# A change to a kernel

A Trainium2 kernel in Tile. Each change is traced through the code before it is run; then its result is given, and at the end why.

## The inputs

From the reference program:

~~~python
kernel_name = 'mk_metaformer_d2_conv_nhwc128_524ca1'
~~~

The reference program's inputs, by name, type and shape:

~~~text
x: float32 [4, 64, 64, 128]
L0_conv_w_qkv: float32 [128, 384]
L0_conv_w_out: float32 [128, 128]
L0_conv_b_out: float32 [128]
L0_ffn_W: float32 [128, 128]
L0_ffn_V: float32 [128, 128]
L0_ffn_gamma: float32 [128]
L0_ffn_beta: float32 [128]
L1_conv_in_proj_w: float32 [512, 128]
L1_conv_conv_w: float32 [256, 1, 3, 3]
L1_conv_conv_b: float32 [256]
L1_conv_x_proj_w: float32 [4, 40, 256]
L1_conv_dt_proj_w: float32 [4, 256, 8]
L1_conv_dt_proj_b: float32 [4, 256]
L1_conv_A_logs: float32 [1024, 16]
L1_conv_Ds: float32 [1024]
L1_conv_norm_g: float32 [256]
L1_conv_norm_b: float32 [256]
L1_conv_out_proj_w: float32 [128, 256]
L1_ffn_gate_w: float32 [64, 128]
L1_ffn_gate_b: float32 [64]
L1_ffn_weight1: float32 [64, 129, 512]
L1_ffn_weight2: float32 [64, 513, 128]
~~~

## The kernel

This version passes the check below. Parts that the changes do not touch are left out, as marked.

~~~python
from contextlib import ExitStack
import concourse.bass as bass
import concourse.tile as tile
from concourse import mybir
from concourse._compat import with_exitstack
from concourse.masks import make_identity
F32 = mybir.dt.float32
AF = mybir.ActivationFunctionType
ALU = mybir.AluOpType
AX = mybir.AxisListType
PSUM = bass.MemoryType.PSUM
DRAM = bass.MemoryType.DRAM
P = 128
B, HW, C = 4, 64, 128
L = HW * HW
CH = 512
NCH = L // CH
RPC = CH // HW
HEADS, DH = 4, 32
D, N, R, K = 256, 16, 8, 4
ND = D // P
NB, BLOCK = 4, 114
DT_ROWS = 0, 96
LP = -(-L // (NB * BLOCK)) * NB * BLOCK
E, HID, TOPK = 64, 512, 8
# ... lines 26 to 29 left out
def chunk(c):
    return slice(c * CH, (c + 1) * CH)
def tokens(t):
    return slice(t * P, (t + 1) * P)
# ... lines 34 to 36 left out
def layer_norm(nc, ps, work, mean_of, x, out, eps):
    n = len(x)
    mean = ps.tile([P, CH], F32, tag="mm", name="ln_mean")
# ... lines 40 to 46 left out
    var = ps.tile([P, CH], F32, tag="mm", name="ln_var")
# ... lines 48 to 50 left out
    nc.scalar.activation(sd, var, AF.Sqrt, bias=eps)
# ... lines 52 to 54 left out
def constant(nc, pool, value, name, shape=(P, 1)):
    t = pool.tile(list(shape), F32, name=name, tag=name)
    nc.vector.memset(t, value)
    return t
# ... lines 59 to 72 left out
def attention_of_small(ctx, tc, a, x1, wx, flag):
    nc = tc.nc
    cst = ctx.enter_context(tc.tile_pool(name="at_c", bufs=1))
    NJ = L // P
    KB = 3
    SB = 3
    ident = cst.tile([P, P], F32, name="ident")
    make_identity(nc, ident)
    mean_of = constant(nc, cst, 1.0 / C, "mean_of", (P, P))
    ones = constant(nc, cst, 1.0, "ones", (P, DH))
    eps6 = constant(nc, cst, 1e-6, "eps6")
    eps5 = constant(nc, cst, 1e-5, "eps5")
# ... lines 85 to 90 left out
    same_head = constant(nc, cst, 0.0, "same_head", (P, P))
# ... lines 92 to 95 left out
    def prepare(b, big, work, ps):
# ... lines 97 to 99 left out
        sums = work.tile([P, 2, NCH], F32, tag="sums", name="sums")
        for c in range(NCH):
# ... lines 102 to 105 left out
            for n, (t, w) in enumerate(((q, wq), (k, wk))):
# ... lines 107 to 114 left out
            for j in range(4):
                nc.tensor.matmul(pt[:, j, :], ln[:, tokens(j)], wv, start=True, stop=True)
# ... lines 117 to 123 left out
        for n, (t, gain, name) in enumerate(((q, 1.0, "q"), (k, 10.0, "k"))):
# ... lines 125 to 130 left out
            kept.append(d)
# ... lines 132 to 134 left out
    def groups_of(b, c, work, q, k, v):
        for t0 in range(0, NJ, KB):
            n = min(KB, NJ - t0)
            w = work.tile([P, KB, HEADS, CH], F32, tag="w", name="w", bufs=3)
            for u in range(0, n * HEADS, SB):
                yield b, c, q, k, v, t0, n, w, range(u, min(u + SB, n * HEADS))
    def attend(stream, work, ps):
        def scores(b, c, q, k, v, t0, n, w, units):
            s = ps.tile([P, SB, CH], F32, tag="s", name="s")
            for j, u in enumerate(units):
                t, i = divmod(u, HEADS)
                rows = slice(DH * i, DH * i + DH)
                nc.tensor.matmul(
                    s[:, j, :], k[rows, tokens(t0 + t)], q[rows, chunk(c)], start=True, stop=True
# ... lines 149 to 152 left out
        def weighted(av, b, c, q, k, v, t0, n, w, units):
            for u in units:
                t, i = divmod(u, HEADS)
                rows = slice(DH * i, DH * i + DH)
                nc.tensor.matmul(
                    av[rows, :],
                    v[:, t0 + t, rows],
# ... lines 160 to 163 left out
        def added(t0, n, w):
            total = work.tile([P, HEADS, CH], F32, tag="total", name="total")
            nc.vector.tensor_add(total, w[:, 0], w[:, 1])
            if n == 3:
                nc.vector.tensor_add(total, total, w[:, 2])
            return t0, n, total
        def counted(den, t0, n, total):
            for i in range(HEADS):
                nc.tensor.matmul(
                    den[DH * i : DH * i + DH, :],
                    ones,
                    total[:, i, :],
# ... lines 176 to 185 left out
        def projected(b, c, o):
# ... lines 187 to 190 left out
            nc.vector.scalar_tensor_tensor(x, s[:, 0, :], bo, x, ALU.add, ALU.add)
            nc.sync.dma_start(x1[b][:, chunk(c)], x)
        ahead = []
        def next_scores():
            group = next(stream, None)
            if group is not None:
                scores(*group)
                ahead.append(group)
        next_scores()
        next_scores()
        sums, quotient, n_groups = [], None, 0
        while ahead:
            group = ahead.pop(0)
            b, c, _, _, _, t0, n, w, units = group
# ... lines 205 to 211 left out
            if units[-1] + 1 == n * HEADS:
                sums.append(added(t0, n, w))
# ... lines 214 to 219 left out
            if quotient is not None and (n_groups == 6 or not ahead):
# ... lines 221 to 226 left out
    ):
        kept = [prepare(b, big, work, ps) for b in range(B)]
        nc.vector.tensor_mul(largest[:, 2, :], largest[:, 0, :], largest[:, 1, :])
        pt = ps.tile([P, CH], F32, tag="qk", name="bound_ps")
# ... lines 231 to 233 left out
        pt = ps.tile([P, CH], F32, tag="qk", name="bound_t_ps")
        nc.tensor.matmul(pt[0:1, :P], bound, ident, start=True, stop=True)
# ... lines 236 to 243 left out
    ):
        def load(b):
            got = []
            for name, d in zip("qkv", kept[b]):
                t = big.tile(list(d.shape), F32, tag=name, name=f"{name}_at_{b}")
                nc.sync.dma_start(t, d)
                got.append(t)
            return got
        def stream():
            ahead = load(0)
            for b in range(B):
# ... lines 255 to 257 left out
                for c in range(NCH):
                    yield from groups_of(b, c, work, *now)
# ... lines 260 to 263 left out
    ):
        for b in range(B):
            for c in range(NCH):
# ... lines 267 to 273 left out
                nc.scalar.copy(t, pt)
                nc.sync.dma_start(wx[b][:, chunk(c)], t)
@with_exitstack
def attention_of_any(ctx, tc, a, x1, wx):
    nc = tc.nc
    cst = ctx.enter_context(tc.tile_pool(name="at_c", bufs=1))
    big = ctx.enter_context(tc.tile_pool(name="at_b", bufs=2))
    work = ctx.enter_context(tc.tile_pool(name="at_w", bufs=2))
    dram = ctx.enter_context(tc.tile_pool(name="at_d", bufs=2, space=DRAM))
    ps = ctx.enter_context(tc.tile_pool(name="at_p", bufs=2, space=PSUM))
    ident = cst.tile([P, P], F32, name="ident")
    make_identity(nc, ident)
    mean_of = constant(nc, cst, 1.0 / C, "mean_of", (P, P))
    eps6 = constant(nc, cst, 1e-6, "eps6")
    eps5 = constant(nc, cst, 1e-5, "eps5")
# ... lines 289 to 294 left out
    NJ = L // P
# ... lines 296 to 302 left out
    def heads(b, p, ln):
# ... lines 304 to 308 left out
        ):
            t = big.tile([P, L], F32, tag=name, name=f"{name}_{b}_{p}")
            sums = work.tile([P, NCH], F32, tag="sums", name="sums")
            for c in range(NCH):
                pt = ps.tile([P, CH], F32, tag="mm", name="qk_ps")
# ... lines 314 to 325 left out
            got.append(t)
# ... lines 327 to 330 left out
    def values(b, p, ln):
        v = big.tile([P, NJ, 2, 2 * DH], F32, tag="v", name=f"v_{b}_{p}", bufs=1)
        nc.gpsimd.memset(v[:, :, :, DH:], 1.0)
        for g in range(NJ // 8):
            pt = ps.tile([P, 8, 2, DH], F32, tag="mm", name="v_ps")
            for j in range(8):
                nc.tensor.matmul(
                    pt[:, j, :, :],
                    ln[:, tokens(8 * g + j)],
                    wv[:, 64 * p : 64 * p + 64],
                    start=True,
                    stop=True,
                )
            nc.vector.tensor_copy(v[:, 8 * g : 8 * g + 8, :, 0:DH], pt)
        return v
    def attend(b, p, x, q, k, v):
        part = work.tile([P, 2, NJ, NCH], F32, tag="part", name="part", bufs=1)
        for t in range(NJ):
            for c in range(NCH):
                s = ps.tile([P, 2, CH], F32, tag="s", name="s_max")
                for i in range(2):
                    nc.tensor.matmul(
                        s[:, i, :],
                        q[i][:, tokens(t)],
# ... lines 355 to 358 left out
                nc.vector.reduce_max(part[:, :, t, c], s, axis=AX.X)
        top = work.tile([P, 2, NJ], F32, tag="top", name="top")
        nc.vector.tensor_reduce(top, part, AX.X, ALU.max, negate=True)
        for i in range(2):
            pt = ps.tile([P, CH], F32, tag="mm", name="top_ps")
            nc.tensor.matmul(pt[:NJ, :P], top[:, i, :], ident, start=True, stop=True)
# ... lines 365 to 372 left out
        for c in range(NCH):
            def weights(t):
                s = ps.tile([P, 2, CH], F32, tag="s", name="s")
                for i in range(2):
                    nc.tensor.matmul(
                        s[:, i, :],
                        k[:, tokens(t)],
# ... lines 380 to 407 left out
            pt = ps.tile([P, CH], F32, tag="mm", name="o_ps")
            nc.tensor.matmul(pt, wo[:, p, :], o, start=True, stop=True)
            if p == 0:
                nc.vector.scalar_tensor_tensor(
                    x[:, chunk(c)], pt, bo, x[:, chunk(c)], ALU.add, ALU.add
# ... lines 413 to 415 left out
    def finish(b, x):
        nc.sync.dma_start(x1[b], x)
        for c in range(NCH):
            ln = work.tile([P, CH], F32, tag="ln_o", name="ln_o", bufs=1)
            layer_norm(nc, ps, work, mean_of, [x[:, chunk(c)]], [ln], eps5)
            pt = ps.tile([P, CH], F32, tag="mm", name="wx_ps")
            nc.tensor.matmul(pt, w_ffn, ln, start=True, stop=True)
            t = work.tile([P, CH], F32, tag="wx_o", name="wx_o", bufs=1)
            nc.scalar.copy(t, pt)
# ... lines 425 to 429 left out
    for n, (b, p) in enumerate(units):
        now = *ahead, values(b, p, ln[b])
# ... lines 432 to 440 left out
def rnn(ctx, tc, a, x1, wx, x2):
    nc = tc.nc
    cst = ctx.enter_context(tc.tile_pool(name="rn_c", bufs=1))
    work = ctx.enter_context(tc.tile_pool(name="rn_w", bufs=2))
    ident = cst.tile([P, P], F32, name="ident")
    make_identity(nc, ident)
    vt = loaded(nc, cst, a["v_ffn"], "v_ffn")
    affine = loaded(nc, cst, a["bn"], "bn")
    eps5 = constant(nc, cst, 1e-5, "eps5")
    half = constant(nc, cst, 0.5, "half")
# ... lines 451 to 461 left out
    nc.scalar.activation(t[:, 0:1], mv[:, 1:2], AF.Sqrt, bias=eps5)
# ... lines 463 to 466 left out
    for b in range(B):
        nc.vector.tensor_scalar(
            z[:, b, :], z[:, b, :], t[:, 2:3], t[:, 4:5], ALU.mult, ALU.add
        )
    moved = cst.tile([P, B * NCH], F32, name="moved")
    with tc.tile_pool(name="rn_p", bufs=2, space=PSUM) as ps:
        pt = ps.tile([P, CH], F32, tag="one", name="guess_ps", bufs=1)
# ... lines 474 to 476 left out
        for c in range(NCH):
            for b in range(B):
                nc.scalar.activation(
# ... lines 480 to 482 left out
                    bias=guess,
                )
            for sweep in range(SWEEPS):
                for b in range(B):
# ... lines 487 to 491 left out
                    if sweep + 1 < SWEEPS:
                        nc.scalar.activation(now, s, AF.Sigmoid)
                        continue
# ... lines 495 to 510 left out
        pt = ps.tile([P, CH], F32, tag="one", name="most_ps", bufs=1)
        nc.tensor.matmul(pt[0:1, :P], most, ident, start=True, stop=True)
# ... lines 513 to 516 left out
    with tc.If(nc.values_load(flag) > 0):
        one_by_one(tc, ident, vt, z, y, x1, x2)
def one_by_one(tc, ident, vt, z, y, x1, x2):
# ... lines 520 to 523 left out
    ):
# ... lines 525 to 527 left out
        for c in range(L // steps):
            pt = ps.tile([P, steps, B], F32, tag="step", name="step")
            nc.tensor.matmul(
                pt,
                ident,
# ... lines 533 to 555 left out
def selective_scan(ctx, tc, a, x2, x3):
    dram = ctx.enter_context(tc.tile_pool(name="ss_d", bufs=1, space=DRAM))
    def stored(name):
        return [
            [dram.tile([P, ND, LP], F32, tag=f"{name}{b}{o}", name=f"{name}_{b}_{o}") for o in "rc"]
            for b in range(B)
        ]
    us, ys = stored("u"), stored("y")
    gates = [
        [dram.tile([P, ND, CH], F32, tag=f"z{b}{c}", name=f"z_{b}_{c}") for c in range(NCH)]
# ... lines 566 to 568 left out
    scans(tc, a, us, ys)
    scan_outputs(tc, a, x2, ys, gates, x3)
@with_exitstack
def scan_inputs(ctx, tc, a, x2, us, gates):
    nc = tc.nc
    cst = ctx.enter_context(tc.tile_pool(name="si_c", bufs=1))
    big = ctx.enter_context(tc.tile_pool(name="si_b", bufs=1))
    work = ctx.enter_context(tc.tile_pool(name="si_w", bufs=2))
    ps = ctx.enter_context(tc.tile_pool(name="si_p", bufs=4, space=PSUM))
    ident = cst.tile([P, P], F32, name="ident")
    make_identity(nc, ident)
    mean_c = constant(nc, cst, 1.0 / C, "mean_c", (P, P))
    eps6 = constant(nc, cst, 1e-6, "eps6")
    w_in = loaded(nc, cst, a["w_in"], "w_in")
    w_conv = loaded(nc, cst, a["w_conv"], "w_conv")
    b_conv = loaded(nc, cst, a["b_conv"], "b_conv")
    zeros = constant(nc, cst, 0.0, "zeros", (P, LP - L))
    taps = [(0, 0)] + [
        (dy, dx) for dy in (-1, 0, 1) for dx in (-1, 0, 1) if (dy, dx) != (0, 0)
    ]
    diag = cst.tile([P, ND, 9, P], F32, name="diag")
    for h in range(ND):
        for n in range(9):
            nc.vector.tensor_scalar_mul(diag[:, h, n, :], ident, w_conv[:, h, n : n + 1])
    for b in range(B):
        ln = big.tile([P, L], F32, tag="ln", name=f"ln_{b}")
        for c in range(NCH):
            x = work.tile([P, CH], F32, tag="x", name="x")
            nc.sync.dma_start(x, x2[b][:, chunk(c)])
            layer_norm(nc, ps, work, mean_c, [x], [ln[:, chunk(c)]], eps6)
        xin = big.tile([P, ND, L], F32, tag="xin", name=f"xin_{b}")
        for c in range(NCH):
            z = work.tile([P, ND, CH], F32, tag="z", name="z")
            for h in range(2 * ND):
                pt = ps.tile([P, CH], F32, tag="mm", name="in_ps")
                nc.tensor.matmul(
                    pt, w_in[:, h * P : (h + 1) * P], ln[:, chunk(c)], start=True, stop=True
                )
                if h < ND:
                    nc.vector.tensor_copy(xin[:, h, chunk(c)], pt)
                else:
                    nc.scalar.activation(z[:, h - ND, :], pt, AF.Silu)
            nc.sync.dma_start(gates[b][c], z)
        for h in range(ND):
            u = big.tile([P, L], F32, tag="u", name=f"u_{b}", bufs=2)
            image = xin[:, h, :].rearrange("p (h w) -> p h w", w=HW)
            for c in range(NCH):
                pt = ps.tile([P, RPC, HW], F32, tag="conv", name="conv_ps")
                for n, (dy, dx) in enumerate(taps):
                    top, end = max(c * RPC, -dy), min((c + 1) * RPC, HW - dy)
                    left, right = max(0, -dx), min(HW, HW - dx)
                    nc.tensor.matmul(
                        pt[:, top - c * RPC : end - c * RPC, left:right],
                        diag[:, h, 3 * (dy + 1) + dx + 1, :],
                        image[:, top + dy : end + dy, left + dx : right + dx],
                        start=n == 0,
                        stop=n == len(taps) - 1,
                    )
                nc.scalar.activation(
                    u[:, chunk(c)],
                    pt.rearrange("p h w -> p (h w)"),
                    AF.Silu,
                    bias=b_conv[:, h : h + 1],
                )
            by_columns = big.tile([P, L], F32, tag="uc", name=f"uc_{b}", bufs=2)
            nc.gpsimd.tensor_copy(
                by_columns.rearrange("p (w h) -> p w h", w=HW),
                u.rearrange("p (h w) -> p w h", w=HW),
            )
            for o, t in enumerate((u, by_columns)):
                nc.sync.dma_start(us[b][o][:, h, :L], t)
                nc.sync.dma_start(us[b][o][:, h, L:], zeros)
@with_exitstack
def scans(ctx, tc, a, us, ys):
    nc = tc.nc
    cst = ctx.enter_context(tc.tile_pool(name="sc_c", bufs=1))
    work = ctx.enter_context(tc.tile_pool(name="sc_w", bufs=2))
    dram = ctx.enter_context(tc.tile_pool(name="sc_d", bufs=4, space=DRAM))
    ps = ctx.enter_context(tc.tile_pool(name="sc_p", bufs=2, space=PSUM))
    T, W, NS, Q = BLOCK, NB * BLOCK, 4, N // 4
# ... lines 649 to 655 stand in the diff
    make_identity(nc, ident)
    ident32 = cst.tile([P, 32], F32, name="ident32")
    fold = cst.tile([P, HALF], F32, name="fold")
    for i in range(4):
        rows = slice(32 * i, 32 * i + 32)
        nc.vector.tensor_copy(ident32[rows], ident[rows, rows])
    for i in range(2):
        rows = slice(HALF * i, HALF * i + HALF)
        nc.vector.tensor_copy(fold[rows], ident[rows, rows])
    w_x = loaded(nc, cst, a["w_x"], "w_x")
    w_dt = cst.tile([P, K, P], F32, name="w_dt")
    one = cst.tile([P, 1], F32, name="one")
    nc.vector.reduce_sum(one, ident[:, R : R + 1 + DT_ROWS[1] : DT_ROWS[1]], axis=AX.X)
    for h, row in enumerate(DT_ROWS):
        nc.sync.dma_start(w_dt[row : row + R + 1], a["w_dt"][:, :, h * P : (h + 1) * P])
    ds = loaded(nc, cst, a["ds"], "ds")
    na = loaded(nc, cst, a["a_logs"], "a_logs")
    nc.scalar.activation(na, na, AF.Exp)
    nc.vector.tensor_scalar_mul(na, na, -1.0)
    skip = cst.tile([P, ND], F32, name="skip")
    nc.vector.reduce_sum(skip, ds.rearrange("p k h -> p h k"), axis=AX.X)
# ... lines 677 to 688 stand in the diff
        return bass.AP(
            ring.tensor,
            rows_ap.offset,
            [rows_ap.ap[0], [rest[1] - first, 2], [rest[0] - first, 2], [1, T]],
        )
    class Window:
        def __init__(self, b, k, w):
            self.b, self.k, self.w = b, k, w
            self.tokens = slice(w * W, w * W + W)
            self.back = k >= 2
            self.first = w == (NW - 1 if self.back else 0)
            self.blocks = list(range(NB))[:: -1 if self.back else 1]
            self.data = slice(0, T) if self.back else slice(1, 1 + T)
            self.into = T if self.back else 0
            self.outof = 0 if self.back else T
        def order(self, ap):
            return backwards(ap) if self.back else ap
    quarters = [0, 32, 64, T - 32]
    def split(of, to):
        of = of.rearrange("p (i t) -> p i t", i=NB)
        return (
            (of[:, :, :96].rearrange("p i (s t) -> p s i t", t=32), to[:, :3]),
            (of[:, :, T - 32 :], to[:, 3]),
# ... lines 712 to 727 stand in the diff
        nc.sync.dma_start(
            v.c_rows.rearrange("i n t -> n i t"),
            xd[64 : 64 + N].rearrange("n (i t) -> n i t", i=NB),
        )
        yield 1
# ... lines 733 to 799 stand in the diff
            self.c_at = nth // ND % C_RING * NB * 4 * T
        def load(self):
            if self.h:
                return
            v = self.v
            to = c_ring[:, self.c_at : self.c_at + NB * 4 * T]
            nc.sync.dma_start(
                to.rearrange("p (i t) -> p i t", i=NB),
                v.c_rows[:, 4 * self.q : 4 * self.q + 4, :]
                .rearrange("(o i) n t -> o i (n t)", o=1)
                .to_broadcast([P, NB, 4 * T]),
            )
        def decay(self, which):
            v = self.v
            for n in which:
                at = 4 * self.q + n
                nc.scalar.activation(
                    window_of(decays, slice(0, P), self, n, 1),
                    v.dt[:, self.h].rearrange("p (j i t) -> p j i t", j=2, i=2),
                    AF.Exp,
                    scale=na[:, v.k, self.h, at : at + 1],
                )
        def carry(self):
            return self.v.carry[:, self.h, self.q, :]
    class Tile:
        def __init__(self, p):
            self.p = p
            self.lanes = {}
        def add(self, g, nth):
            self.lanes[g.lane] = (g, nth, g.v.blocks[nth])
            self.back = g.v.back
        def columns(self, at=0):
            low, high = min(self.lanes), max(self.lanes)
# ... lines 833 to 838 stand in the diff
                    bank = self.db[:, SKIP + lane * LANE :][:, :LANE]
                    at = g.v.data.start + quarter
                    nc.tensor.matmul(
                        bank.rearrange("p (n t) -> p n t", n=4)[:, :, at : at + 32],
                        g.v.dtu[rows, g.h, s, :],
# ... lines 844 to 849 stand in the diff
            return of[:, columns].rearrange("p (n t) -> p n t", t=T + 1)[:, :, at]
        def slot(self, ring, shift=0):
            at = lane_of(ring, self.p, 0) + shift
            return ring[:, at : at + 2 * LANE]
        def carry_in(self, before):
            lanes = [lane for lane, (_, nth, _) in self.lanes.items() if nth]
            if lanes:
                v = self.lanes[lanes[0]][0].v
                nc.vector.tensor_copy(
                    self.edge(self.db[:, SKIP:], lanes, v.into),
                    self.edge(before.slot(states), lanes, v.outof),
                )
            for lane, (g, nth, _) in self.lanes.items():
                if nth == 0:
                    begin(g.v)
                    nc.vector.tensor_copy(
                        self.edge(self.db[:, SKIP:], [lane], g.v.into), g.carry()
                    )
        def scan(self):
            order = backwards if self.back else (lambda ap: ap)
            nc.vector.tensor_tensor_scan(
                order(self.slot(states)[:, self.columns()]),
                order(self.slot(decays, 1 if self.back else 0)[:, self.columns()]),
                order(self.db[:, self.columns(SKIP)]),
                0.0,
                ALU.mult,
                ALU.add,
            )
# ... lines 878 to 884 stand in the diff
            data = next(iter(self.lanes.values()))[0].v.data
            at = [g.c_at + i * 4 * T for _, (g, _, i) in sorted(self.lanes.items())]
            first = c_ring[:, at[0] :]
            c = bass.AP(
                c_ring.tensor,
# ... lines 890 to 902 stand in the diff
                for h in range(ND):
                    nc.tensor.matmul(
                        v.y[HALF * h : HALF * h + HALF, r, :W],
                        skips[rows, h, :],
                        v.u[rows, h, :],
                        start=True,
                        stop=False,
                    )
        for r in range(2):
            rows = slice(HALF * r, HALF * r + HALF)
            for h, g in enumerate(pair):
# ... lines 914 to 934 stand in the diff
            first, nth = len(tiles), 0
            for w in list(range(NW))[:: -1 if k >= 2 else 1]:
                v = Window(b, k, w)
                todo.append(v)
                for q in range(Q):
                    for h in range(ND):
                        g = Group(v, h, q, h, first + 2 * nth, len(groups))
                        nth += 1
                        groups.append(g)
                        tiles += [Tile(p) for p in range(len(tiles), g.start + NB)]
                        for j in range(NB):
# ... lines 946 to 952 stand in the diff
        before = todo[todo.index(v) - 1]
        if v.first:
            v.carry = work.tile([P, ND, Q, 4], F32, tag="carry", name="carry")
            nc.vector.memset(v.carry, 0.0)
# ... lines 957 to 966 stand in the diff
                made[v] = True
            return wait or 0
        def start(v):
            v.steps = project(v)
            v.wait = forward(v)
            running.append(v)
        def projections():
            for v in list(running):
                v.wait -= 1
                if v.wait <= 0:
                    v.wait = forward(v)
                if made[v]:
                    running.remove(v)
        def decay(p, which):
            g = by_start.get(p)
            if g is not None:
# ... lines 983 to 988 stand in the diff
                if g is not None and g.h == 1:
                    sum_of([by_start[g.start - 2], g], n)
        def finished(p):
# ... lines 992 to 998 stand in the diff
                tiles[p + 1].fill()
            if p in range(len(tiles)):
                tiles[p].scan()
            if p + 1 in range(len(tiles)):
                tiles[p + 1].carry_in(tiles[p] if p >= 0 else None)
# ... lines 1004 to 1015 stand in the diff
    nc = tc.nc
    cst = ctx.enter_context(tc.tile_pool(name="so_c", bufs=1))
    work = ctx.enter_context(tc.tile_pool(name="so_w", bufs=2))
    ps = ctx.enter_context(tc.tile_pool(name="so_p", bufs=3, space=PSUM))
    mean_d = constant(nc, cst, 1.0 / D, "mean_d", (P, P))
    eps5 = constant(nc, cst, 1e-5, "eps5")
    norm = loaded(nc, cst, a["norm"], "norm")
    w_out = loaded(nc, cst, a["w_out"], "w_out")
    for b in range(B):
        by_columns = work.tile([P, ND, L], F32, tag="yc", name=f"yc_{b}")
        nc.sync.dma_start(by_columns, ys[b][1][:, :, :L])
        other = by_columns.rearrange("p d (w h) -> p d h w", w=HW)
        for c in range(NCH):
            y = work.tile([P, ND, CH], F32, tag="y", name="y")
            nc.sync.dma_start(y, ys[b][0][:, :, chunk(c)])
            for h in range(ND):
                rows = y[:, h].rearrange("p (h w) -> p h w", w=HW)
                nc.vector.tensor_add(rows, rows, other[:, h, c * RPC : (c + 1) * RPC, :])
            t = work.tile([P, ND, CH], F32, tag="t", name="ln_y")
            layer_norm(
                nc, ps, work, mean_d, [y[:, h] for h in range(ND)], [t[:, h] for h in range(ND)], eps5
            )
            z = work.tile([P, ND, CH], F32, tag="z", name="z_back")
            nc.sync.dma_start(z, gates[b][c])
            for h in range(ND):
                nc.vector.tensor_scalar(
                    t[:, h, :], t[:, h, :], norm[:, 0, h : h + 1], norm[:, 1, h : h + 1],
                    ALU.mult, ALU.add,
                )
            nc.vector.tensor_mul(t, t, z)
            pt = ps.tile([P, CH], F32, tag="out", name="out_ps")
            for h in range(ND):
                nc.tensor.matmul(
                    pt, w_out[:, h, :], t[:, h, :], start=h == 0, stop=h == ND - 1
                )
            x = work.tile([P, CH], F32, tag="x", name="x_back")
            nc.sync.dma_start(x, x2[b][:, chunk(c)])
            nc.vector.tensor_add(x, x, pt)
            nc.sync.dma_start(x3[b][:, chunk(c)], x)
@with_exitstack
def experts(ctx, tc, a, x3, out):
    nc = tc.nc
    cst = ctx.enter_context(tc.tile_pool(name="ex_c", bufs=1))
    big = ctx.enter_context(tc.tile_pool(name="ex_b", bufs=1))
    work = ctx.enter_context(tc.tile_pool(name="ex_w", bufs=2))
    ps = ctx.enter_context(tc.tile_pool(name="ex_p", bufs=2, space=PSUM))
    ident = cst.tile([P, P], F32, name="ident")
    make_identity(nc, ident)
    mean_of = constant(nc, cst, 1.0 / C, "mean_of", (P, P))
    eps5 = constant(nc, cst, 1e-5, "eps5")
    w_gate = loaded(nc, cst, a["w_gate"], "w_gate")
    b_gate = loaded(nc, cst, a["b_gate"], "b_gate")
    b1 = loaded(nc, cst, a["b1"], "b1")
    b2 = loaded(nc, cst, a["b2"], "b2")
    pooled = cst.tile([P, E, B], F32, name="pooled")
    xs, chosen = [], []
    for pair in range(B // 2):
        lns = []
        logits = big.tile([P, L], F32, tag="logits", name="logits")
        for i in range(2):
            b = 2 * pair + i
            x = big.tile([P, L], F32, tag=f"x{b}", name=f"x_{b}")
            nc.sync.dma_start(x, x3[b])
            xs.append(x)
            ln = big.tile([P, L], F32, tag=f"ln{i}", name=f"ln_{b}")
            lns.append(ln)
            rows = slice(E * i, E * i + E)
            for c in range(NCH):
                layer_norm(nc, ps, work, mean_of, [x[:, chunk(c)]], [ln[:, chunk(c)]], eps5)
                pt = ps.tile([P, CH], F32, tag="mm", name="gate_ps")
                nc.tensor.matmul(pt[rows], w_gate, ln[:, chunk(c)], start=True, stop=True)
                nc.vector.tensor_scalar_add(logits[rows, chunk(c)], pt[rows], b_gate[rows])
        t = work.tile([P, 3], F32, tag="sm", name="sm")
        nc.vector.tensor_reduce(t[:, 0:1], logits, AX.X, ALU.max, negate=True)
        nc.scalar.activation(logits, logits, AF.Exp, bias=t[:, 0:1], accum_out=t[:, 1:2])
        nc.vector.reciprocal(t[:, 2:3], t[:, 1:2])
        nc.vector.tensor_scalar_mul(logits, logits, t[:, 2:3])
        top = work.tile([P, TOPK], F32, tag="top", name="top")
        nc.vector.max(top, logits)
        kept = big.tile([P, L], F32, tag=f"kept{pair}", name=f"kept_{pair}")
        nc.vector.match_replace(kept, top, logits, 0.0)
        nc.vector.tensor_sub(kept, logits, kept)
        chosen.append(kept)
        for i in range(2):
            b = 2 * pair + i
            rows = slice(E * i, E * i + E)
            acc = ps.tile([P, E], F32, tag="acc", name="pool_ps")
            for g in range(L // CH):
                pl = ps.tile([P, 4, P], F32, tag="mm", name="ln_t_ps")
                pw = ps.tile([P, 4, E], F32, tag="mw", name="kept_t_ps")
                for j in range(4):
                    nc.tensor.matmul(
                        pl[:, j, :], lns[i][:, tokens(4 * g + j)], ident, start=True, stop=True
                    )
                for j in range(4):
                    nc.tensor.matmul(
                        pw[:, j, :],
                        kept[rows, tokens(4 * g + j)],
                        ident[rows, rows],
# ... lines 1115 to 1118 left out
                nc.scalar.copy(sl, pl)
# ... lines 1120 to 1130 left out
    for e0 in range(0, E, half):
        pt = ps.tile([P, half, NHC, B], F32, tag="mm", name="h_ps")
# ... lines 1133 to 1144 left out
        part = hidden[:, e0 : e0 + half]
        bias = b1[:, e0 : e0 + half, :].rearrange("p e (n o) -> p e n o", o=1)
        nc.vector.tensor_add(part, pt, bias.to_broadcast([P, half, NHC, B]))
        nc.scalar.activation(part, part, AF.Gelu)
    pt = ps.tile([P, E, B], F32, tag="mm", name="e_ps")
# ... lines 1150 to 1165 left out
    bias = b2.rearrange("p (e o) -> p e o", o=1)
    nc.vector.tensor_add(
        outs.rearrange("p b e -> p e b"), pt, bias.to_broadcast([P, E, B])
    )
    for pair in range(B // 2):
        pt = ps.tile([P, P], F32, tag="mw", name="outs_t_ps")
        nc.tensor.matmul(
            pt,
            outs[:, 2 * pair : 2 * pair + 2, :].rearrange("p b e -> p (b e)"),
            ident,
# ... lines 1176 to 1180 left out
        for i in range(2):
            b = 2 * pair + i
            rows = slice(E * i, E * i + E)
            for c in range(NCH):
                po = ps.tile([P, CH], F32, tag="mm", name="scatter_ps")
                nc.tensor.matmul(
                    po, by_expert[rows], chosen[pair][rows, chunk(c)], start=True, stop=True
# ... lines 1188 to 1191 left out
def model(tc, a, out):
    with tc.tile_pool(name="between", bufs=1, space=DRAM) as pool:
        def images(name):
            return [
                pool.tile([P, L], F32, tag=f"{name}{b}", name=f"{name}_{b}") for b in range(B)
# ... lines 1197 to 1202 left out
def laid_out(i):
# ... lines 1204 to 1207 left out
    def each_head(w):
        pair = heads_of(w)
        out = np.zeros((C, 2, 2, P), w.dtype)
# ... lines 1211 to 1213 left out
    def apart(w):
        out = np.zeros((K, P, D), w.dtype)
        out[:, 32 : 32 + N], out[:, 64 : 64 + N] = w[:, R : R + N], w[:, R + N :]
        for row in DT_ROWS:
            out[:, row : row + R] = w[:, :R]
        return out
    def turned(w):
        return w.reshape(*w.shape[:-1], 2, 2, P // 2).swapaxes(-3, -2).reshape(*w.shape)
# ... lines 1222 to 1225 left out
    arrays = {
        "x": i["x"].reshape(B * L, C).T,
# ... lines 1228 to 1235 left out
        "w_ffn": i["L0_ffn_W"].T,
        "v_ffn": i["L0_ffn_V"].T,
        "bn": np.stack([i["L0_ffn_gamma"], i["L0_ffn_beta"]], axis=1),
        "w_in": np.concatenate([ip[:D].T, turned(ip[D:].T)], axis=1),
        "w_conv": cw.reshape(ND, P, 9).transpose(1, 0, 2),
        "b_conv": i["L1_conv_conv_b"].reshape(ND, P).T,
        "w_x": apart(i["L1_conv_x_proj_w"]).reshape(K, P, ND, P).transpose(3, 2, 0, 1),
        "w_dt": np.concatenate(
            [i["L1_conv_dt_proj_w"].transpose(2, 0, 1), i["L1_conv_dt_proj_b"][None]], axis=0
        ),
        "a_logs": i["L1_conv_A_logs"].reshape(K, ND, P, N).transpose(2, 0, 1, 3),
        "ds": i["L1_conv_Ds"].reshape(K, ND, P).transpose(2, 0, 1),
        "norm": turned(np.stack([i["L1_conv_norm_g"], i["L1_conv_norm_b"]]))
        .reshape(2, ND, P)
        .transpose(2, 0, 1),
        "w_out": turned(i["L1_conv_out_proj_w"]).reshape(C, ND, P).transpose(2, 1, 0),
        "w_gate": i["L1_ffn_gate_w"].T,
# ... lines 1253 to 1256 left out
        "b2": w2[:, HID, :].T,
    }
    return {k: np.ascontiguousarray(v) for k, v in arrays.items()}
def kernel(**inputs):
# ... lines 1261 to 1274 left out
    return np.ascontiguousarray(got.T).reshape(B, HW, HW, C)
~~~

## The check

Each version is built for the chip and then run in the instruction-level simulator with its race detector on. The run must end, and the outputs must be finite and agree with the reference within bounds. A version can fail by a data race, a semaphore race, a deadlock, NaN or inf, wrong values, a read of memory that it has not written, or a refusal by the build. The simulator fills memory that was never written with NaN and refuses most reads of bytes that still belong to an earlier tile. Tile gives a tile its slot at its first write; tiles of one tag take their slots in the order in which the code first writes them, while other ready work may be reordered; a deadlock over slots is found when the kernel is built.

## Change 1, to the kernel above

~~~diff
--- before.py
+++ after.py
@@ -649,7 +649,8 @@
     NW = LP // W
     HALF = P // 2
     LANE = 4 * (T + 1)
-    RING, H_RING, C_RING = 8, 14, 3
+    RINGS = 8, 4, 14
+    C_RING = 3
     LEAD = 4
     SKIP = CH - LANE
     ident = cst.tile([P, P], F32, name="ident")
@@ -677,12 +678,15 @@
     skips = cst.tile([P, ND, HALF], F32, name="skips")
     for h in range(ND):
         nc.vector.tensor_scalar_mul(skips[:, h], fold, skip[:, h : h + 1])
-    decays = cst.tile([P, RING * 2 * LANE + 1], F32, name="decays")
+    decays = cst.tile([P, RINGS[0] * 2 * LANE + 1], F32, name="decays")
     nc.vector.memset(decays, 0.0)
-    states = cst.tile([P, H_RING * 2 * LANE], F32, name="states")
+    states = cst.tile([P, RINGS[1] * 2 * LANE], F32, name="states")
+    products = cst.tile([P, RINGS[2] * 2 * LANE], F32, name="products")
+    slots = {id(ring): n for ring, n in zip((decays, states, products), RINGS)}
+    zeros = constant(nc, cst, 0.0, "zeros", (P, P))
     c_ring = cst.tile([P, C_RING * NB * 4 * T], F32, name="c_ring")
     def lane_of(ring, p, lane):
-        return (2 * (p % (RING if ring is decays else H_RING)) + lane) * LANE
+        return (2 * (p % slots[id(ring)]) + lane) * LANE
     def window_of(ring, rows, g, n, at):
         first, *rest = (lane_of(ring, g.start + i, g.lane) for i in g.v.blocks)
         rows_ap = ring[rows, first + n * (T + 1) + at :]
@@ -712,16 +716,16 @@
         )
     def project(v):
         k = v.k
-        yield 2
+        yield 1
         v.u = work.tile([P, ND, W], F32, tag="u", name="u", bufs=3)
         nc.sync.dma_start(v.u, us[v.b][k % 2][:, :, v.tokens])
-        yield 3
+        yield 2
         x_ps = ps.tile([P, CH], F32, tag="mm0", name="x_ps", bufs=1)
         for h in range(ND):
             nc.tensor.matmul(
                 x_ps[:, :W], w_x[:, h, k, :], v.u[:, h, :], start=h == 0, stop=h == ND - 1
             )
-        yield 2
+            yield 1
         xd = work.tile([P, W], F32, tag="xd", name="xd", bufs=1)
         nc.scalar.activation(xd, x_ps[:, :W], AF.Identity, bias=one)
         v.c_rows = dram.tile([NB, N, T], F32, tag="c", name="c_rows")
@@ -733,67 +737,75 @@
         b_rows = work.tile([32 + N, NS, NB, 32], F32, tag="b_rows", name="b_rows")
         for of, to in split(xd[32 : 32 + N], b_rows[32:]):
             nc.scalar.copy(to, of)
-        yield 3
-        dts = []
+        yield 5
+        pts = []
         for h, row in enumerate(DT_ROWS):
             rows = slice(row, row + R + 1)
-            pt = ps.tile([P, CH], F32, tag=f"mm{h}", name="dt_ps", bufs=1)
-            nc.tensor.matmul(pt[:, :W], w_dt[rows, k, :], xd[rows], start=True, stop=True)
-            dts.append(pt)
+            pt = ps.tile([P, CH], F32, tag=f"mm{h}", name="dt_ps", bufs=1)[:, :W]
+            nc.tensor.matmul(pt, w_dt[rows, k, :], xd[rows], start=True, stop=True)
+            pts.append(pt)
         yield 1
         e_dtu = work.tile([P, ND * NS * P], F32, tag="e", name="e_dtu", bufs=1)
         e = e_dtu[:, : ND * W].rearrange("p (h t) -> p h t", h=ND)
-        for h, pt in enumerate(dts):
-            nc.scalar.activation(e[:, h], pt[:, :W], AF.Abs)
-        yield 1
+        v.dt = work.tile([P, ND, W], F32, tag="dt", name="dt")
+        for to, func in ((e, AF.Abs), (v.dt, AF.Relu)):
+            for h in range(ND):
+                nc.scalar.activation(to[:, h], pts[h], func)
+            yield 1
         if v is todo[0]:
             nc.scalar.preload_act_table_set("natural_log_exp_and_others")
         nc.scalar.activation(e, e, AF.Exp, scale=-1.0)
-        small = work.tile([P, ND, W], F32, tag="small", name="small", bufs=1)
-        nc.scalar.activation(small, e, AF.Copy, scale=-0.5, bias=1.0)
+        yield 1
+        log = work.tile([P, ND, W], F32, tag="log", name="log", bufs=1)
+        nc.scalar.activation(log, e, AF.Copy, scale=-0.5, bias=1.0)
+        yield 1
         for h in range(ND):
+            nc.scalar.activation(pts[h], e[:, h], AF.Ln, bias=1.0)
+        for h in range(ND):
+            nc.gpsimd.tensor_mul(log[:, h], log[:, h], e[:, h])
             yield 1
-            nc.gpsimd.tensor_mul(small[:, h], small[:, h], e[:, h])
-        yield 2
-        nc.scalar.activation(e, e, AF.Ln, bias=1.0)
-        v.dt = work.tile([P, ND, W], F32, tag="dt", name="dt")
-        for h in range(ND + 1):
+        for h in range(ND):
+            nc.vector.tensor_max(log[:, h], pts[h], log[:, h])
             yield 1
-            if h < ND:
-                nc.vector.tensor_max(small[:, h], small[:, h], e[:, h])
-            if h:
-                nc.vector.scalar_tensor_tensor(
-                    v.dt[:, h - 1], dts[h - 1][:, :W], 0.0, small[:, h - 1], ALU.max, ALU.add
-                )
+            nc.gpsimd.tensor_add(v.dt[:, h], v.dt[:, h], log[:, h])
+        yield 1
         dtu = e_dtu.rearrange("p (h s i t) -> p h s i t", h=ND, s=NS, i=NB)
-        for h in range(ND):
+        v.dtu = work.tile([P, ND, NS, P], F32, tag="dtu_t", name="dtu_t")
+        v.b_diag = work.tile([P, NS, N, 32], F32, tag="b_diag", name="b_diag")
+        b_ps = ps.tile([P, NS, N], F32, tag="mm0", name="b_ps", bufs=1)
+        def times_u(h):
             for (dt, to), (u, _) in zip(split(v.dt[:, h], dtu[:, h]), split(v.u[:, h], dtu[:, h])):
                 nc.gpsimd.tensor_mul(to, dt, u)
-            yield 1
-        v.dtu = work.tile([P, ND, NS, P], F32, tag="dtu_t", name="dtu_t")
-        for h in range(ND):
+        def turned(h):
             pt = ps.tile([P, NS, P], F32, tag="mm1", name="dtu_ps", bufs=1)
             for i in range(NS):
                 part = dtu[:, h, i].rearrange("p i t -> p (i t)")
                 nc.tensor.transpose(pt[:, i, :], part, ident)
-            if h:
-                b_ps = ps.tile([P, NS, N], F32, tag="mm0", name="b_ps", bufs=1)
-                for i in range(NS):
-                    part = b_rows[32 : 32 + N, i].rearrange("n i t -> n (i t)")
-                    nc.tensor.transpose(b_ps[:, i, :], part, ident[32 : 32 + N, 32 : 32 + N])
-            yield 1
-            nc.scalar.copy(v.dtu[:, h], pt)
-            if not h:
-                yield 1
-        v.b_diag = work.tile([P, NS, N, 32], F32, tag="b_diag", name="b_diag")
-        for i in range(NS):
+            return pt
+        def diagonal(i):
             nc.vector.tensor_mul(
                 v.b_diag[:, i],
                 b_ps[:, i].rearrange("p (n o) -> p n o", o=1).to_broadcast([P, N, 32]),
                 ident32.rearrange("p (o t) -> p o t", o=1).to_broadcast([P, N, 32]),
             )
-            if i == 1:
-                yield 1
+        times_u(0)
+        yield 1
+        times_u(1)
+        for i in range(NS):
+            part = b_rows[32 : 32 + N, i].rearrange("n i t -> n (i t)")
+            nc.tensor.transpose(b_ps[:, i, :], part, ident[32 : 32 + N, 32 : 32 + N])
+        yield 1
+        pt = turned(0)
+        diagonal(0)
+        yield 1
+        nc.scalar.copy(v.dtu[:, 0], pt)
+        yield 1
+        pt = turned(1)
+        diagonal(1)
+        diagonal(2)
+        yield 1
+        nc.scalar.copy(v.dtu[:, 1], pt)
+        diagonal(3)
     class Group:
         def __init__(self, v, h, q, lane, start, nth):
             self.v, self.h, self.q, self.lane, self.start = v, h, q, lane, start
@@ -833,6 +845,9 @@
             return slice(at + low * LANE, at + (high + 1) * LANE)
         def fill(self):
             self.db = ps.tile([P, 2 * CH], F32, tag="db", name="db")
+            y = summed[-1]
+            taken = {i for _, _, i in self.lanes.values()}
+            free = [i for i in range(NB) if y is not None and not (i in taken or i ^ 2 in taken)]
             for s, quarter in enumerate(quarters):
                 for lane, (g, _, i) in self.lanes.items():
                     rows = slice(32 * i, 32 * i + 32)
@@ -844,6 +859,11 @@
                         g.v.b_diag[rows, s, 4 * g.q : 4 * g.q + 4, :],
                         start=True,
                         stop=True,
+                    )
+                for i in free:
+                    rows = slice(32 * i, 32 * i + 32)
+                    nc.tensor.matmul(
+                        y[:, i // 2, :T], zeros[rows], zeros[rows, :T], start=False, stop=False
                     )
         def edge(self, of, lanes, at):
             columns = slice(min(lanes) * LANE, (max(lanes) + 1) * LANE)
@@ -878,7 +898,7 @@
         def carry_out(self):
             for lane, (g, nth, _) in self.lanes.items():
                 if nth == NB - 1:
-                    nc.gpsimd.tensor_copy(
+                    nc.scalar.copy(
                         g.carry(), self.edge(self.slot(states), [lane], g.v.outof)
                     )
         def times_c(self):
@@ -890,13 +910,18 @@
                 first.offset,
                 [first.ap[0], [at[-1] - at[0] or T, len(at)], [T, 4], [1, T]],
             )
-            h = self.slot(states)[:, self.columns()]
-            h = h.rearrange("p (l n t) -> p l n t", n=4, t=T + 1)[:, :, :, data]
-            nc.gpsimd.tensor_mul(h, h, c)
+            h, to = (
+                self.slot(ring)[:, self.columns()]
+                .rearrange("p (l n t) -> p l n t", n=4, t=T + 1)[:, :, :, data]
+                for ring in (states, products)
+            )
+            nc.gpsimd.tensor_mul(to, h, c)
+    summed = [None]
     def sum_of(pair, n):
         v, q = pair[0].v, pair[0].q
         if q == 0 and n == 0:
             v.y = ps.tile([P, 2, CH], F32, tag="y", name="y", bufs=1)
+            summed.append(v.y)
         if q == 0 and n == 0 and v.k == 0:
             for r in range(2):
                 rows = slice(HALF * r, HALF * r + HALF)
@@ -914,21 +939,20 @@
                 nc.tensor.matmul(
                     v.y[HALF * h : HALF * h + HALF, r, :W],
                     ident[rows, rows],
-                    window_of(states, rows, g, n, v.data.start),
+                    window_of(products, rows, g, n, v.data.start),
                     start=q == 0 and n == 0 and v.k > 0,
                     stop=q == Q - 1 and n == 3,
                 )
+        if n == 3:
+            summed.append(v.y if q < Q - 1 else None)
     def finish(v):
-        if v.first and not v.back:
-            v.total = work.tile([P, ND, LP], F32, tag="total", name="total", bufs=1)
+        to = ys[v.b][v.k % 2][:, :, v.tokens]
+        if v.k < 2:
+            v.sum = work.tile([P, ND, W], F32, tag="sum", name="sum")
+            nc.scalar.copy(v.sum, v.y[:, :, :W])
         else:
-            v.total = todo[todo.index(v) - 1].total
-        to, y = v.total[:, :, v.tokens], v.y[:, :, :W]
-        if v.k < 2:
-            nc.scalar.copy(to, y)
-        else:
-            nc.vector.tensor_add(to, to, y)
-            nc.sync.dma_start(ys[v.b][v.k % 2][:, :, v.tokens], to)
+            nc.vector.tensor_add(v.sum, v.sum, v.y[:, :, :W])
+        nc.sync.dma_start(to, v.sum)
     todo, groups, tiles = [], [], []
     for b in range(B):
         for k in (0, 2, 1, 3):
@@ -946,7 +970,7 @@
                             tiles[g.start + j].add(g, j)
     by_start = {g.start: g for g in groups}
     by_end = {g.start + NB - 1: g for g in groups}
-    first_of = {groups[i * ND * Q].start: v for i, v in enumerate(todo)}
+    by_first = {groups[i * ND * Q].start: v for i, v in enumerate(todo)}
     def begin(v):
         if hasattr(v, "carry"):
             return
@@ -957,10 +981,11 @@
         else:
             v.carry = before.carry
     with tc.manual_schedule():
-        BEFORE = 28
+        BEFORE = 30
         running = []
         made = {v: False for v in todo}
-        starts = [g.start for g in groups[:: ND * Q]]
+        firsts = [g.start for g in groups[:: ND * Q] if g.v.first][1:]
+        pauses = [start - 12 + i for start in firsts for i in range(2)]
         def forward(v):
             wait = next(v.steps, None)
             if wait is None:
@@ -983,6 +1008,11 @@
                 if 0 in which:
                     g.load()
                 g.decay(which)
+        def before(p):
+            v = by_first.get(p - 12)
+            if v is not None and v.back:
+                v.sum = work.tile([P, ND, W], F32, tag="sum", name="sum")
+                nc.sync.dma_start(v.sum, ys[v.b][v.k % 2][:, :, v.tokens])
         def sums(p):
             for n in range(4):
                 g = by_end.get(p - 3 - n)
@@ -992,7 +1022,6 @@
             g = by_end.get(p - 7)
             if g is not None and g.h == 1 and g.q == Q - 1:
                 finish(g.v)
-        after = 0
         for p in range(-BEFORE, len(tiles) + 8):
             finished(p)
             if p + 1 in range(len(tiles)):
@@ -1004,12 +1033,15 @@
             if p in range(len(tiles)):
                 tiles[p].carry_out()
                 tiles[p].times_c()
+            before(p)
             sums(p)
             decay(p + LEAD, (0, 1))
             decay(p + LEAD - 1, (2, 3))
-            while after < len(todo) and starts[after] - BEFORE <= p:
-                start(todo[after])
-                after += 1
+            if p in pauses:
+                continue
+            if (turn := p + BEFORE - 2 * sum(p >= pause for pause in pauses[1::2])) % 16 == 0:
+                if turn // 16 < len(todo):
+                    start(todo[turn // 16])
             projections()
 @with_exitstack
 def scan_outputs(ctx, tc, a, x2, ys, gates, x3):
~~~

### Trace

1. The hunks, in order.
- Constants: `RINGS = 8, 4, 14`; `states` drops from 14 slots to 4.
- New SBUF tiles: `products` (14 slots) and `zeros` [128,128]; `lane_of` looks up the slot count by ring.
- `project`: yields retimed; Relu goes into `v.dt`; Ln is written back into PSUM `pts[h]`; `small` becomes `log`; `b_ps` (tag mm0) is transposed before `turned(0)`; copies and `diagonal` are interleaved.
- `fill`: zero matmuls with `start=False` into `y[:, i // 2, :T]`.
- `carry_out` moves to ScalarE; `times_c` writes `products`.
- `sum_of` reads `products` and keeps the `summed` list.
- `finish`: `total` is removed; tag "sum" [128,2,456] goes to `ys` by DMA in both directions.
- Schedule: `BEFORE = 30`, `pauses`, `before(p)` loading `v.sum` from `ys`, new start rule.

2. Geometry. T = 114, W = 456, LP = 4104, NW = 9, LANE = 460. A window has 8 groups, and the rule `turn % 16` matches `first + 2 * nth`. The last group of a chain starts at first+142, so tiles reach first+145 and the next chain begins at first+146. `todo` holds 144 windows.

3. Space, per partition. One slot is 920 × 4 = 3680 B. `products` adds 51,520 B and `zeros` 512 B. `states` frees 36,800 B and `total` frees 2 × 4104 × 4 = 32,832 B. "sum" adds 2 × 3648 = 7296 B. The net is about −10 KB. PSUM tags stay mm0 (1 bank), mm1 (1), db (2 × 2), y (2): 8 banks.

4. Start rule. `firsts[0]` = 146, so pauses are 134, 135, then 280, 281. Window 0 starts at p = −30 (turn 0), window 8 at p = 98 (start 128). At p = 114, turn 144 starts todo[9], whose first tile is 146: 32 steps ahead, with two paused steps. At p = 130, turn 160 starts todo[10], first tile 162. After 135 the turn is p + 28, so todo[11] starts at 148 for tile 178. For the next chain, todo[18] starts at 260 for tile 292. Every window is started once, and p never needs a paused value.

5. Is a projection ready in time? The yields sum to 1+2+2, the one or two around the `c_rows` DMA, then 5+1+2+1+1+1+2+2+1+5 = 21, about 27 to 28. `start` and `projections()` fall in the same step, which takes one off. `v.dt` is finished 6 yields before the end, ahead of `decay` at start−4 (26 steps after the launch). `b_diag` is finished by about step 27, and `fill` runs at start−1 (step 29). There is a margin of at least two steps.

6. Do the mm0 and mm1 slots clash between overlapping windows, launched 16 apart? Window A holds `x_ps` at steps 2–4, `pts` from about 11 to 20–21 (last read `tensor_max`), `b_ps` from about 23 to 27, and `dtu_ps` from 24 to 27. Window B writes `x_ps` (mm0) at its step 2, which is A's step 18. That lies inside A's hold of `pts[0]` on mm0.

7. Step 6 needs exact counts. For A: launch at step 0, where `yield 1` expires at once, so the u DMA is at 0. The x matmuls fall at 2 and 3, `xd` at 4, `b_rows` at 5 (or 6), dt matmuls at 10, Abs 11, Relu 12, Exp 13, Copy 14, Ln and mul h0 at 15, mul h1 at 16, `tensor_max` h0 at 17, add h0 and max h1 at 18, add h1 at 19. B's first `x_ps` write is at 16+2 = 18, after A's last read of `pts[0]` at 17. With one hidden extra yield both fall at 18, and `running` serves A first. B's `xd` read is at 20. A's `b_ps` transposes come at 21, `diagonal` at 22, 24 and 25, and B's dt matmuls at 26, after A's last mm0 and mm1 reads at 25. The slots hand over in order. With the pauses both are frozen together; todo[10] launches at 130, 16 unpaused steps after 114.

8. Ln on PSUM: `activation(pts[h], e[:, h], AF.Ln, bias=1.0)` writes fp32 from ScalarE, legal, after Abs and Relu have read the bank. `tensor_max` has one PSUM input. The GpSimd operands `log`, `e`, `v.dt` are SBUF. The result is relu(x) + max(ln(1+e), e(1−e/2)), the earlier formula.

9. `states` with 4 slots: tile p is scanned at p, read by `carry_in` of p+1, `carry_out` and `times_c` in step p. It is overwritten at p+4, so no reader remains. `products` covers g.start to g.start+3 and is read up to end+6 = start+9 for an h = 1 group, and up to start+11 for its h = 0 partner, within 14 slots, as before. Only the `data` columns are written, and `window_of` reads from `v.data.start` for T elements.

10. The "sum" tag has two slots. A back window loads at start+12; `finish` runs at by_end+7 = (start+14+3)+7 = start+24. The next load is at start+28, so at most one is live within a chain. At the change from a forward chain: its last window (first+128) finishes at first+152, and the back chain's first window loads at first+146+12 = 158. That window is w = 8, whose `ys` tokens were stored at 152. The `ys` tile is a pool tile, so the read follows the write. The values are forward sum plus backward `y`, the same as `total`.

11. Zero matmuls: what do they write? `y = summed[-1]` is `v.y` after q's n = 3 pass for q < 3, and after the first `sum_of`; it is None after the last. In the tile, `free` needs i and i^2 both absent from `taken`. Lanes are offset by 2 tiles, so the blocks are (2,0) or (3,1), and `free` is {1,3} or {0,2}: banks `i // 2` = 0 and 1. The output covers 128 partitions, columns 0–113. All four matmul groups of the first `sum_of` (two r, two h) have already written `:W` on both halves and both banks, so the written bits are set and zero is added. Values are unchanged.

12. Row tiles into one bank. `zeros[rows]` has 32 partitions at 32i: row tile i. The `sum_of` matmuls into the same banks use `ident[rows, rows]` with 64 rows at 0 or 64, into bank r. The Trainium skill, "PSUM — Partial Sum Buffer", states that different row tiles may not access one bank at the same time without software synchronisation, and that this raises a collision. Tile gives two TensorE instructions queue order only. Within one `fill`, bank 0 always gets the same i, so the zero matmuls agree among themselves. Across steps bank 0 receives row 32 at one tile, rows 0–63 from `sums`, then row 0 at the next. Bank 1 receives rows 96 or 64, and rows 64–127. The rows lie inside the `sum_of` row range for each bank, which shares array rows with it. The last zero matmul of `fill(p+1)` is directly followed on TensorE by `sums(p)`, which starts with r = 0, rows 0–63, bank 0, overlapping the row groups of the bank-0 zero matmul. The measured collision concerns different row tiles of one tiling mode; row 0 and row 32 writes to bank 0 are separated by `sum_of` or db matmuls, yet on a step without sums only four db matmuls of the new quarter 0 lie between, using those rows in other banks. Whether that separation suffices, the Trainium skill does not say.

13. Weighing. No fault is certain in the printed lines. Slot handovers on mm0, mm1 and "sum" close by steps 7 and 10, with a margin of one step. The riskiest new access is the zero matmul into `y`; `free` and `y[:, i // 2, :T]` keep each row tile to the bank of its half and add zero to written elements. A bank conflict remains possible. The forecast is a pass.

Verdict before the run: it passes the check (chance of passing: 62 in 100).

### Result

The version failed with a data race.

~~~text
PsumBankConflict: PSUM bank conflict (core 0): PE WRITE(y_54362) and the earlier PE WRITE(y_54362) both use PSUM bank 6, partitions 0-31, and nothing orders them: the earlier instruction is PE instruction #11201 and engine PE is only synchronized with PE instructions through #11174. PSUM collision: two Tensor Engine matmuls from different row tiles (stationary operands at SBUF partitions 32 and 0, tiling mode 32x128) write the same PSUM bank quadrant (partitions 0-127 and 0-127) without ordering. The PE array runs different row tiles of one tiling mode concurrently; on trn2 this is NRT error 1004 (PSUM_COLLISION) at 4 or more fp32 columns per matmul and silently wrong sums at 1-2 columns.
Prior Instruction I-54395 :  PE Matmult out=[dt.float32@y_54362_set:[[1024, 128], [1, 114]]] in=[dt.float32@zeros_54094_set+4096:[[128, 32], [1, 114]], dt.float32@zeros_54094_set+4096:[[128, 32], [1, 128]]] start_tensor_calc=False stop_tensor_calc=False tile_size=(32, 128) tile_position=(32, 0) 
Current Instruction I-54412 :  PE Matmult out=[dt.float32@y_54362_set:[[1024, 128], [1, 114]]] in=[dt.float32@zeros_54094_set:[[128, 32], [1, 114]], dt.float32@zeros_54094_set:[[128, 32], [1, 128]]] start_tensor_calc=False stop_tensor_calc=False tile_size=(32, 128) tile_position=(0, 0) 
~~~

## Trying a fix

Step 12 found this fault: the two instructions are the zero matmuls of `fill` for `i` = 1 (partition 32) and `i` = 0, both writing bank 6, partitions 0-127. Giving each `i` its own output quadrant keeps all four row tiles apart without dropping any matmul.

~~~diff
--- before.py
+++ after.py
@@ -864,5 +864,5 @@
                     rows = slice(32 * i, 32 * i + 32)
                     nc.tensor.matmul(
-                        y[:, i // 2, :T], zeros[rows], zeros[rows, :T], start=False, stop=False
+                        y[rows, i // 2, :T], zeros[rows, rows], zeros[rows, :T], start=False, stop=False
                     )
         def edge(self, of, lanes, at):
~~~

With `rows` as output partitions, `i` = 0 writes partitions 0-31 and `i` = 1 writes 32-63, so row tiles of this mode never share a bank quadrant. Count and streamed columns stay; each matmul feeds 32 output partitions instead of 128. The elements were already written by `sum_of`, and zero is added. The new 32 by 32 tile shape and a later fault hidden by this early stop are the risks; a pass is likelier. Chance of passing: 80 in 100.

The patched version passed the check.

The run confirms the check accepts one output quadrant per `i`; it does not show the 32 by 32 zero matmuls beside the 64-row `sum_of` writes on a chip, where the patched version was not run. The patch cures the pair by placement. It keeps the count and the 114 streamed columns, and gives up 96 of the 128 output partitions that each zero matmul covered. No other printed write needs the mend.

## Why change 1 failed

The deciding rule stands in the message and in the Trainium skill, "PSUM — Partial Sum Buffer": row tiles of one tiling mode run concurrently, so their writes to one bank quadrant need ordering by software. Queue order on TensorE does not count.

Before the change only `sum_of` wrote `y`, with one 64-row tile per bank `r`. An overlap at 114 columns would raise the collision error on a chip.

The trace in hindsight. Step 12 found the pair: "bank 0 receives row 32 at one tile", then "row 0 at the next". It cited the rule and noted that Tile gives queue order only. It then left the question open on "Whether that separation suffices", treating intervening matmuls as a possible ordering, though no printed line makes the second write wait and the page that the step cites leaves that synchronisation to software. Step 13 closed it with "keep each row tile to the bank of its half", but a half holds two 32-row tiles: `i // 2` maps i = 0 and 1 to one bank. The patched version separates them by output quadrant instead.

Step 12's "step without sums" does not occur between these writes. The h = 1 groups end four tiles apart and n runs 0 to 3, so `sum_of` runs every step while `y` is set. Quarter 0 has two db matmuls, one per lane, not four. Step 5 lists one yield too many: the printed yields from the 5 onward add up to 20, not 21, for a printed total of 26. Step 6's claim that B's write at A's step 18 lies inside A's hold of `pts[0]` is false; step 7's counts follow the printed yields and put A's last read at 17.

To carry over. When matmuls take 32-row or 64-row stationary slices at different start partitions, list for each PSUM bank every row tile that writes it, within a loop trip and across successive ones. Two row tiles of one tiling mode on one bank quadrant need a wait or an explicit drain between them, separate banks or separate output quadrants; other matmuls issued between them do not count as ordering for the check.
